# A change to a kernel

A Trainium2 kernel in raw Bass. Each change is traced through the code before it is run; then its result is given, and at the end why.

## The kernel

This version passes the check below. Parts that the changes do not touch are left out, as marked.

~~~python
from contextlib import ExitStack
import concourse.bass as bass
from concourse import mybir
ALU = mybir.AluOpType
ACT = mybir.ActivationFunctionType
AX = mybir.AxisListType.X
F32 = mybir.dt.float32
I32 = mybir.dt.int32
U32 = mybir.dt.uint32
BF16 = mybir.dt.bfloat16
P = 128
G = 5
NG = 5
K = G * NG
WIN = 128
TB = 7
# ... lines 17 to 23 stand in the diff
    R = w_rel.shape[0]
    A = edge_attr.shape[1]
    S = E // (P * K)
    NT = -(-N // P)
    NN = NT * P
    FULL = N // P
    PART = N - FULL * P
    WB = P // WD
    UB = WB // WU
    NP = NT // 2
    HW = NT * WD
    RUNS = E // GRAIN
# ... lines 36 to 42 stand in the diff
    NB = NT // TB
    CNT = D
    M0 = D + 1 + A
    HALF = R * D // 2
    assert S * P * K == E and NB * TB == NT and NB % 2 == 0 and HALF == 512
    assert FULL == NT - 1 and S <= P and WIN == P and NT % 2 == 0 and WD == 2 and 2 * NODE_BITS < 32
    FP, FR = 125, RUNS // 125
    HC = 5
    assert FP * FR == RUNS and FR % (2 * HC) == 0
# ... lines 52 to 62 left out
    full_at = [unit_slot(b, UB - 1) for b in range(NT)]
# ... lines 64 to 66 left out
    mid_at = []
    for n in range(NB):
# ... lines 69 to 72 left out
        at = {"x1a": free_from(shift_at[n] + 1, 1)}
        at["x1b"] = free_from(at["x1a"] + 2, 1)
        at["sq"] = at["x1b"] + 2
        at["std"] = at["sq"] + 1
        at["norm"] = at["std"] + 1
        at["h"] = at["norm"] + 1
        at["hTa"] = free_from(at["h"] + 1, 1)
        at["hTb"] = free_from(at["hTa"] + 2, 1)
        at["pend"] = at["hTb"] + 2
        at["basea"] = free_from(at["hTb"] + 2, 2)
        at["baseb"] = free_from(at["basea"] + 3, 2)
        at["split"] = at["baseb"] + 3
        at["done"] = at["split"] + 2
        mid_at.append(at)
    bank_uses = sorted([(turn_at[m], "turn", m) for m in range(NP)]
# ... lines 88 to 109 stand in the diff
    runs = nc.dram_tensor("edge_runs", (RUNS, P), I32, kind="Internal").ap()
    counts = [nc.dram_tensor(f"counts{h}", (NT // 2 * P, NT * P), BF16, kind="Internal").ap() for h in range(2)]
    with ExitStack() as ctx:
        def sb(name, shape, dt=F32):
            return ctx.enter_context(nc.sbuf_tensor(name, shape, dt))
        def sem(name):
            return ctx.enter_context(nc.semaphore(name))
        SUMC = NN + WIN
        arena = sb("arena", [P, 2 * SUMC + 3 * NT * D // 2])
        sum0, sum1, work = arena[:, 0:SUMC], arena[:, SUMC:2 * SUMC], arena[:, 2 * SUMC:]
        x_sb = sb("x_sb", [P, NT, D])
        idx, rel, last = (work[:, i * S * K:(i + 1) * S * K].rearrange("p (s k) -> p s k", k=K) for i in range(3))
# ... lines 122 to 150 left out
        IN_BATCH = 11
# ... lines 152 to 155 left out
        red = batch[:, 0:4 * D].rearrange("p (b d) -> p b d", b=4)
        inv_cnt = sb("inv_cnt", [P, NT])
# ... lines 158 to 185 left out
        wrel_flat = wrel[:, :, :].rearrange("p r d -> p (r d)")
        erows = wrel_flat[:, 0:P].bitcast(I32)
        keys = wrel_flat[:, 2 * P:4 * P].rearrange("p (q e) -> p q e", q=2)
        etmp = wrel_flat[:, 4 * P:6 * P].bitcast(I32).rearrange("p (q e) -> p q e", q=2)
        cand, cand_e, cand_col = (wrel_flat[:, i * P:(i + 1) * P] for i in range(3))
        kcol = wrel_flat[:, 6 * P:8 * P].rearrange("p (q w) -> p q w", q=2)
        o = NT * P
        cblk = arena[:, 0:o].bitcast(BF16).rearrange("p (b t n) -> p b t n", b=2, t=NT)
        cblk_f = arena[:, 0:o].bitcast(BF16).rearrange("p (b c) -> p b c", b=2)
        sums2 = [arena[:, o + q * ROOM:o + (q + 1) * ROOM] for q in range(2)]
        o += 2 * ROOM
# ... lines 197 to 207 stand in the diff
        ps_t = ps[:, 0:4, :].rearrange("p (b q) c -> p b (q c)", b=2)
        ps_r = ps[:, 4:8, :].rearrange("p (b q) c -> p b q c", b=2)
        s_idx = sem("s_idx")
        s_typ = sem("s_typ")
# ... lines 212 to 250 left out
        s_add = sem("s_add")
        def family(prefix, names):
            return {n: sem(f"{prefix}_{n}") for n in names}
        NSTEPS = 6
        NORM = ["sum", "cen", "sq", "var", "std", "rstd", "norm"]
        FA = family("table", NORM + ["hT", "relu", "rows", "actout", "dveout"])
        FB = family("mid", NORM + ["cols", "sumT", "x1", "cnt", "inv", "h", "hT", "back", "sign", "bias", "base",
                                   "y", "yhi", "xbase", "res1", "ymid", "ylow", "bank", "evicted", "mean", "pend"])
# ... lines 259 to 265 stand in the diff
        cloaded = [sem(f"cloaded{q}") for q in range(PLACES)]
        tstored = [sem(f"tstored{b}") for b in range(TB)]
        ystored = [sem(f"ystored{b}") for b in range(2)]
        LY = [family(f"ly{n}", ["free", "staged", "oh", "win", "acc", "attr", "attr_used"]) for n in range(2)]
        got = [[sem(f"got{n}_{g}") for g in range(NG)] for n in range(2)]
# ... lines 271 to 274 left out
        attrv = edge_attr.rearrange("(s p k) a -> s p (k a)", p=P, k=K)
        MOST = S * -(-N // WIN)
        def edges(v):
            return v.rearrange("(s p k) -> p s k", p=P, k=K)
# ... lines 279 to 284 left out
        def for_steps(eng, body, before=None, need_first=False):
            with eng.Fori(0, S) as s:
                t0 = eng.value_load(steps[0:1, bass.ds(s, 1), 0], min_val=0, max_val=MOST)
                t1 = eng.value_load(steps[0:1, bass.ds(s, 1), 1], min_val=1, max_val=MOST)
                first = None
                if need_first:
                    first = eng.value_load(steps[0:1, bass.ds(s, 1), 2], min_val=0, max_val=N - 1)
# ... lines 292 to 303 left out
        def counts_of(b, t0, t1):
            return counts[b % 2][b // 2 * P:(b // 2 + 1) * P, t0 * P:t1 * P]
        def stores_of(b):
            return b // 2 * 16
        def added(s):
            return 1 + s + 2 * batch_of[s]
        def summed(n):
            return 1 + ready[n] + 2 * n
        def bank_free(eng, kind, i):
            if bank_use[kind, i] > 0:
                eng.wait_ge(FB["evicted"], bank_use[kind, i])
        def bank_full(eng, kind, i):
            eng.wait_ge(FB["bank"], bank_use[kind, i] + 1)
        def bank_evicted(eng, kind, i):
            eng.wait_ge(FB["evicted"], bank_use[kind, i] + 1)
# ... lines 319 to 324 left out
        def sum_cols(n, r0, r1, t0, t1):
            return sums2[n % 2][r0:r1, t0 * P:t1 * P]
        def bank_cols(r, t0, t1, c0, c1):
            return ps[0:r, 7, :].rearrange("p (t c) -> p t c", c=P)[:, 0:t1 - t0, c0:c1]
# ... lines 329 to 332 left out
        def node_cols(v, r0, r1, n):
            return v[r0:r1, bass.ds(n * TB * P, TB * P)].rearrange("r (t p) -> r t p", p=P)
        def tile_cols(b, h, c):
            return ps[:, 4 * b + 2 * h:4 * b + 2 * h + 2, :].rearrange("p q c -> p (q c)")[:, 0:TB * P].rearrange(
# ... lines 337 to 345 stand in the diff
            for k in range(g * G, g * G + G):
                pool.indirect_dma_start(
                    msg[:, k, 0:D], None, table,
                    bass.IndirectOffsetOnAxis(ap=istage[:, k:k + 1].bitcast(U32), axis=0)).then_inc(got[g], 16)
        def product_group(pe, ly, got, rows, t, g, bank=0, attr_by_act=False):
            pe.wait_ge(got[g], (t + 1) * (16 * G))
            pe.wait_ge(ly["oh"], t * NG + (g + 1))
            if attr_by_act:
                pe.wait_ge(ly["attr_used"], t * NG + (g + 2))
            for k in range(g * G, g * G + G):
                mm = pe.matmul(ps[0:rows, bank, 0:WIN], msg[:, k, 0:rows], onehot[:, k, :],
                               start=(k == 0), stop=(k == K - 1))
            mm.then_inc(ly["free"], 1)
        def stage_group(ly, s, t, g, eng, copy):
            eng.wait_ge(ly["free"], t * NG + (g + 1))
            copy(istage[:, g * G:g * G + G], slots(idx, s, g)).then_inc(ly["staged"], 1)
        def window_group(dve, ly, rows, s, t, g, attr_by_act=False):
            dve.wait_ge(ly["free"], t * NG + (g + 1))
            if rows > D and not attr_by_act:
                if g == 0:
                    dve.wait_ge(ly["attr"], (t + 1) * 16)
                nc.vector.tensor_tensor(
                    msg[:, g * G:g * G + G, D + 1:M0], attr[:, g * G:g * G + G, :],
                    slots(last, s, g).unsqueeze(2).broadcast_to([P, G, A]), ALU.mult).then_inc(ly["attr_used"], 1)
# ... lines 370 to 372 left out
            ins.then_inc(ly["oh"], 1)
        def add_window(dve, ly, sums, rows, t, at, bank=0):
            dve.wait_ge(ly["free"], t * NG + 2 * NG)
            dve.wait_ge(ly["acc"], t + 1)
            acc = sums[0:rows, bass.ds(at, WIN)]
            nc.vector.tensor_tensor(acc, acc, ps[0:rows, bank, 0:WIN], ALU.add).then_inc(ly["acc"], 1)
        def windows(dve, ly, sums, rows):
# ... lines 380 to 382 left out
            def step(s, t, t0, first):
# ... lines 384 to 387 left out
                dve.wait_ge(ly["oh"], t * NG + NG)
                nc.vector.tensor_scalar(iota_w[:, :], iota_w[:, :], float(WIN), None, ALU.add).then_inc(ly["win"], 1)
# ... lines 390 to 395 left out
        def to_superblocks(dve, own, each, clear):
            nc.vector.memset(clear, 0.0).then_inc(own, 1)
            nc.vector.tensor_scalar(edge0, icol[:, :], float(K), float(-P * K), ALU.mult, ALU.add).then_inc(own, 1)
            def before(s, t0):
                dve.wait_ge(own, find_count(s, t0, each, -BEFORE_STEPS))
                nc.vector.tensor_copy(iota_w[:, :], iota[:, :]).then_inc(own, 1)
                nc.vector.tensor_scalar(edge0, edge0, float(P * K), None, ALU.add).then_inc(own, 1)
            return before
        def window_edges(dve, own, each, s, t):
# ... lines 405 to 410 left out
            nc.vector.tensor_scalar(iota_w[:, :], iota_w[:, :], float(WIN), None, ALU.add).then_inc(own, 1)
# ... lines 412 to 485 left out
                nc.vector.tensor_reduce(stat[:, h, 0, :], xin, AX, ALU.add).then_inc(f["sum"], 1)
# ... lines 487 to 522 left out
        def _(pool):
# ... lines 524 to 537 left out
            nc.gpsimd.tensor_tensor(idx, idx, typ_i, ALU.add).then_inc(s_rowno, 1)
# ... lines 539 to 544 left out
            def gather_runs(m):
                pool.wait_ge(FK["staged"], m + 1)
# ... lines 547 to 558 left out
            with pool.Else():
                nc.gpsimd.memset(sum0, 0.0).then_inc(LY[0]["acc"], 1)
# ... lines 561 to 566 left out
        def _(sp):
            sp.dma_start(dst_f, dst.rearrange("(p c g) -> p c g", p=FP, g=GRAIN)).then_inc(s_dstf, 16)
            sp.dma_start(idx, edges(src)).then_inc(s_idx, 16)
            sp.dma_start(x_sb[:, 0:FULL], xv).then_inc(s_x, 16)
# ... lines 571 to 573 left out
            sp.dma_start(x_sb[0:PART, FULL], x[FULL * P:N, :]).then_inc(s_x, 16)
# ... lines 575 to 587 left out
            def load_attr(s, t, t0=None, first=None):
                sp.wait_ge(LY[0]["attr_used"], t * NG + 1)
                sp.dma_start(attr[:, :, :].rearrange("p k a -> p (k a)"),
                             attrv[bass.ds(s, 1)].rearrange("s p c -> (s p) c")).then_inc(LY[0]["attr"], 16)
            sp.wait_ge(s_plan, 1)
            dense = is_dense(sp)
            def store_counts(b):
                sp.wait_ge(FU["out"], (b + 1) * UB)
                if b >= 2:
                    sp.wait_ge(cstored[b % 2], stores_of(b))
                sp.dma_start(counts_of(b, early[b] * TB, NT),
                             cblk_f[:, b % 2, early[b] * TB * P:]).then_inc(cstored[b % 2], 16)
            def load_piece(i):
                b, t0, t1 = pieces[i]
                if i < WORK_PLACES:
# ... lines 603 to 622 stand in the diff
                for i in range(WORK_PLACES, len(pieces)):
                    load_piece(i)
            with sp.Else():
                for_steps(sp, load_attr)
                def store_y(n, h):
# ... lines 628 to 630 left out
                sp.wait_ge(FB["ylow"], NB)
# ... lines 632 to 636 left out
        def _(act):
# ... lines 638 to 671 left out
            act.wait_ge(s_rowno, 2)
            act.wait_ge(s_edges, 3)
            def write_unit(b, u):
                h = b % 2
# ... lines 676 to 686 stand in the diff
                for k in range(g * G, g * G + G):
                    mark = last[:, s:s + 1, k:k + 1].rearrange("p s k -> p (s k)")
                    ins = nc.scalar.activation(msg[:, k, D + 1:M0], attr[:, k, :], ACT.Copy, scale=mark)
                ins.then_inc(LY[0]["attr_used"], 1)
            def put_back_half(n, half):
                t0, t1 = half_tiles(half)
                bank_full(act, "hT" + half, n)
                count = sum_cols(n, CNT, CNT + 1, t0, t1)
                nc.scalar.activation(count, count, ACT.Sign).then_inc(FB["sign"], 1)
                nc.scalar.copy(sum_cols(n, 0, D, t0, t1).rearrange("p (t c) -> p t c", c=P),
                               bank_cols(D, t0, t1, 0, P)).then_inc(FB["evicted"], 1)
            def take_y_half(n, half):
                t0, t1 = half_tiles(half)
                bank_full(act, "base" + half, n)
                act.wait_ge(FB["norm"], n + 1)
                if has_pend(n):
                    act.wait_ge(FB["pend"], pends(n))
                nc.scalar.copy(mcen[:, t0:t1], bank_cols(P, t0, t1, D, 2 * D)).then_inc(FB["y"], 1)
                nc.scalar.copy(y3d[:, n * TB + t0:n * TB + t1, 0:D],
                               bank_cols(P, t0, t1, D, 2 * D)).then_inc(FB["y"], 1)
            def mid_slot(c):
                for n in range(NB):
                    at = mid_at[n]
# ... lines 710 to 721 left out
            with act.If(dense > 0):
# ... lines 723 to 740 left out
                for j in range(NB - 1):
                    act.wait_ge(FC["res"], (j + 1) * TB)
                    act.dma_start(outv[:, j * TB:(j + 1) * TB, :], x_sb[:, j * TB:(j + 1) * TB, :]).then_inc(s_sent[0], 16)
                act.wait_ge(FC["res"], FULL)
                act.dma_start(outv[:, LATE:FULL, :], x_sb[:, LATE:FULL, :]).then_inc(s_sent[0], 16)
                act.wait_ge(FC["res"], NT)
                act.dma_start(out[FULL * P:N, :], x_sb[0:PART, FULL]).then_inc(s_sent[0], 16)
                act.wait_ge(s_sent[0], 16 * (NB + 1))
            with act.Else():
# ... lines 750 to 776 left out
                act.wait_ge(FC["res"], NB)
                act.dma_start(outv, x_sb[:, 0:FULL, :]).then_inc(s_sent[1], 16)
                act.wait_ge(s_sent[1], 16)
                act.dma_start(out[FULL * P:N, :], x_sb[0:PART, FULL]).then_inc(s_out, 16)
                act.wait_ge(s_out, 16)
        @block.tensor
        def _(pe):
            def hist_step(c, q, first=False, end=False):
                pe.wait_ge(s_hoh, c + 1)
                for k in range(HC):
                    mm = pe.matmul(ps[:, 7, 0:NP], hoh[:, q, k, 0:P], hoh[:, q, k, P:P + NP],
                                   start=(k == 0 and first), stop=(k == HC - 1 and end))
                mm.then_inc(s_hmm, 1)
# ... lines 790 to 815 left out
            def rel_rows(n, h):
                pe.wait_ge(FA["relu"], n + 1)
                for t in range(TB):
# ... lines 819 to 821 left out
                    for q in range(2):
                        bank, half = ps[:, 4 + 2 * ((h + t) % 2) + q, :], slice(q * HALF, (q + 1) * HALF)
                        mm = pe.matmul(bank, hTs[q * D:(q + 1) * D, h, t, :], wrel_flat[q * D:(q + 1) * D, half],
                                       start=True, stop=True)
                    mm.then_inc(FA["rows"], 1)
            def table_batch(n, h):
# ... lines 828 to 831 left out
                for t in range(TB):
                    mm = pe.transpose(tile_cols(0, h, P)[:, t, :], twice[:, h, t].rearrange("p q d -> p (q d)"),
                                      ident[:, :])
                mm.then_inc(FA["hT"], 1)
                if n_from(n, 1):
                    rel_rows(n - 1, 1 - h)
            batches(pe, table_batch)
            rel_rows(NB - 1, 1)
# ... lines 840 to 850 stand in the diff
                bank_free(pe, "turn", m)
                pe.nop(nofuse=True)
                pe.transpose(ps[:, 7, 0:P], keys[:, 0, :], ident[:, :])
                pe.transpose(ps[:, 7, P:2 * P], keys[:, 1, :], ident[:, :]).then_inc(FB["bank"], 1)
            def mid_slot(c):
                for n in range(NB):
                    for half in "ab":
                        t0, t1 = half_tiles(half)
                        if c == mid_at[n]["x1" + half]:
                            pe.wait_ge(s_add, summed(n))
                            bank_free(pe, "x1" + half, n)
                            pe.nop(nofuse=True)
                            for t in range(t0, t1):
                                mm = pe.transpose(bank_cols(P, t0, t1, 0, M0)[:, t - t0, :],
                                                  sum_cols(n, 0, M0, t, t + 1), ident[0:M0, 0:M0])
                            mm.then_inc(FB["bank"], 1)
                        if c == mid_at[n]["hT" + half]:
# ... lines 868 to 870 left out
                            for t in range(t0, t1):
                                mm = pe.transpose(bank_cols(D, t0, t1, 0, P)[:, t - t0, :], msqr[:, t, :], ident[:, :])
                            mm.then_inc(FB["bank"], 1)
                        if c == mid_at[n]["base" + half]:
                            bank_free(pe, "base" + half, n)
                            bank_evicted(pe, "hT" + half, n)
                            pe.wait_ge(FB["sign"], 2 * n + ("ab".index(half) + 1))
                            pe.nop(nofuse=True)
                            for t in range(t0, t1):
# ... lines 880 to 914 stand in the diff
                head = [(i, t) for i in range(N_HEAD) for t in range(*pieces[i][1:])]
                each = -(-len(head) // (LAST - SLOTS - 2))
                for c in range(LAST):
                    if c in turn_at:
                        turn_keys(turn_at.index(c))
                    mid_slot(c)
                    if c < SLOTS:
# ... lines 922 to 928 stand in the diff
                            pe.wait_ge(s_add, added(s - 2) + 1)
                        product_group(pe, LY[0], got[0], M0, s, c % NG, s % 2, attr_by_act=True)
                    if c >= SLOTS + 2:
                        for i, t in head[(c - SLOTS - 2) * each:(c - SLOTS - 1) * each]:
                            tail_matmul(i, t)
                pe.wait_ge(FB["ylow"], NB)
# ... lines 935 to 937 left out
            with pe.Else():
                find_last_products(pe)
                general_products(pe, LY[0], got[0], M0)
                def turn_h(n, h):
# ... lines 942 to 945 left out
                    for t in range(TB):
                        mm = pe.transpose(tile_cols(1, h, P)[0:D, t, :], sqr[:, h, t, :], ident[:, :])
                    mm.then_inc(FB["hT"], 1)
                    pe.wait_ge(FB["back"], n + 1)
                    pe.wait_ge(FB["sign"], n + 1)
                    for t in range(TB):
                        mm = pe.matmul(tile_cols(0, h, P)[:, t, :], cols0[0:M0, h, t, :],
                                       wcomb[0:M0].rearrange("f q d -> f (q d)"), start=True, stop=True)
                    mm.then_inc(FB["base"], 1)
                def mid_batch(n, h):
# ... lines 956 to 959 left out
                    for t in range(TB):
                        mm = pe.transpose(tile_cols(0, h, M0)[:, t, :], cols0[0:M0, h, t, :], ident[0:M0, 0:M0])
                    mm.then_inc(FB["sumT"], 1)
# ... lines 963 to 967 left out
                def turn_sums(n, h):
                    pe.wait_ge(FC["cols1"], n + 1)
                    pe.nop(nofuse=True)
                    for t in range(TB):
                        mm = pe.transpose(tile_cols(1, h, P)[:, t, 0:D], cols1[0:D, h, t, :], ident[0:D, 0:D])
                    mm.then_inc(FC["turned"], 1)
                batches(pe, turn_sums)
        @block.vector
        def _(dve):
# ... lines 977 to 981 left out
            nc.vector.memset(x_sb[:, FULL, :], 0.0).then_inc(s_xfill, 1)
# ... lines 983 to 1051 left out
            dve.sem_inc(LY[0]["free"], NG)
            dve.sem_inc(LY[0]["win"], 1)
            dve.sem_inc(LY[0]["attr_used"], 1)
# ... lines 1055 to 1078 left out
            def stage_runs(m):
                nc.vector.tensor_copy(bstage[:, :], bidx[:, bass.ds(m, 1)]).then_inc(FK["staged"], 1)
            def make_keys(m, k):
                if k == 0:
                    dve.wait_ge(got_runs, (m + 1) * 16)
                else:
                    dve.wait_ge(FK["own"], m * KEY_STEPS + k)
                if k == 0:
                    ins = nc.vector.tensor_single_scalar(etmp[:, 1], erows, (1 << NODE_BITS) - 1, ALU.bitwise_and)
                if k == 1:
                    ins = nc.vector.tensor_scalar(etmp[:, 0], etmp[:, 1], wbase[:, 0:1], None, ALU.subtract)
                if k == 2:
                    ins = nc.vector.tensor_scalar(etmp[:, 1], erows, NODE_BITS + P.bit_length() - 1,
                                                  WD.bit_length() - 1, ALU.arith_shift_right, ALU.arith_shift_left)
                if k == 3:
                    ins = nc.vector.tensor_tensor(keys[:, 0], etmp[:, 0], etmp[:, 1], ALU.add)
                if k == 4:
                    ins = nc.vector.tensor_single_scalar(etmp[:, 1], etmp[:, 0], WD.bit_length() - 1,
                                                         ALU.arith_shift_right)
                if k == 5:
                    ins = nc.vector.scalar_tensor_tensor(out=keys[:, 0], in0=etmp[:, 1], scalar=512.0, in1=keys[:, 0],
                                                         op0=ALU.mult, op1=ALU.add)
                if k == 6:
                    ins = nc.vector.tensor_scalar(etmp[:, 0], erows, NODE_BITS, P - 1, ALU.arith_shift_right,
                                                  ALU.bitwise_and)
                if k == 7:
                    ins = nc.vector.tensor_copy(keys[:, 1], etmp[:, 0])
                if k == 8:
                    ins = nc.vector.tensor_scalar(wbase[:, :], wbase[:, :], float(2 * P), None, ALU.add)
                ins.then_inc(FK["own"], 1)
                if k == KEY_STEPS - 1 and m + 1 < NP:
                    stage_runs(m + 1)
            def take_keys(m):
                bank_full(dve, "turn", m)
                if m >= 1:
                    dve.wait_ge(FU["onehots"], m * (2 * UB))
                nc.vector.tensor_copy(kcol, ps[:, 7, 0:2 * P].rearrange(
# ... lines 1116 to 1125 stand in the diff
            def add_superblock(s):
                n = batch_of[s]
                first = dve.value_load(steps[0:1, s:s + 1, 2], min_val=0, max_val=N - 1)
                at = nc.s_assert_within(
                    first - HOLD * n, 0, ROOM - WIN, skip_runtime_bounds_check_because=
                    "the plan takes this path only where each superblock starts within DRIFT nodes of its place")
                dve.wait_ge(LY[0]["free"], s * NG + 2 * NG)
                dve.wait_ge(s_add, added(s))
                acc = sums2[n % 2][0:M0, bass.ds(at, WIN)]
                nc.vector.tensor_tensor(acc, acc, ps[0:M0, s % 2, 0:WIN], ALU.add).then_inc(s_add, 1)
            def shift_sums(n):
                dve.wait_ge(s_add, summed(n))
                if n >= 1:
                    bank_full(dve, "baseb", n - 1)
                nc.vector.tensor_copy(sums2[(n + 1) % 2][0:M0, 0:ROOM - HOLD],
                                      sums2[n % 2][0:M0, HOLD:ROOM]).then_inc(s_add, 1)
                nc.vector.memset(sums2[(n + 1) % 2][0:M0, ROOM - HOLD:ROOM], 0.0).then_inc(s_add, 1)
            def x1_half(n, half):
                t0, t1 = half_tiles(half)
                bank_full(dve, "x1" + half, n)
                xt = x_sb[:, n * TB + t0:n * TB + t1, :]
                nc.vector.tensor_tensor(xt, xt, bank_cols(P, t0, t1, 0, D), ALU.add).then_inc(FB["x1"], 1)
                nc.vector.tensor_scalar(inv_cnt[:, n * TB + t0:n * TB + t1], bank_cols(P, t0, t1, 0, P)[:, :, CNT], 1.0,
                                        None, ALU.max).then_inc(FB["evicted"], 1)
            def center(n):
                xt = x_sb[:, n * TB:(n + 1) * TB, :]
                dve.wait_ge(FB["x1"], 2 * n + 2)
                nc.vector.tensor_reduce(stat[:, 0, 0, :], xt, AX, ALU.add).then_inc(FB["sum"], 1)
                dve.wait_ge(FB["sum"], n + 1)
                if n:
                    dve.wait_ge(FB["res1"], n)
                nc.vector.scalar_tensor_tensor(out=mcen, in0=spread(stat[:, 0, 0, :]), scalar=-1.0 / D, in1=xt,
                                               op0=ALU.mult, op1=ALU.add).then_inc(FB["cen"], 1)
            def variance(n):
                xt = x_sb[:, n * TB:(n + 1) * TB, :]
# ... lines 1161 to 1163 left out
                nc.vector.tensor_tensor(msqr, mcen, mcen, ALU.mult).then_inc(FB["sq"], 1)
                nc.vector.tensor_tensor(xt, xt, bl[:, :].unsqueeze(1).broadcast_to([P, TB, D]),
                                        ALU.add).then_inc(FB["bias"], 1)
                dve.wait_ge(FB["sq"], n + 1)
                nc.vector.tensor_reduce(stat[:, 0, 1, :], msqr, AX, ALU.add).then_inc(FB["var"], 1)
            def scale(n):
                cnt = inv_cnt[:, n * TB:(n + 1) * TB]
                dve.wait_ge(FB["std"], n + 1)
                nc.vector.reciprocal(stat[:, 0, 1, :], stat[:, 0, 2, :]).then_inc(FB["rstd"], 1)
                bank_evicted(dve, "x1b", n)
                nc.vector.reciprocal(cnt, cnt).then_inc(FB["inv"], 1)
                dve.wait_ge(FB["rstd"], n + 1)
                if n:
                    dve.wait_ge(FB["ylow"], n)
                nc.vector.tensor_tensor(mhb, mcen, spread(stat[:, 0, 1, :]), ALU.mult).then_inc(FB["norm"], 1)
            def add_pend(n):
                b0, b1 = max(n * TB, first_early), (n + 1) * TB
                part = mhb[:, b0 - n * TB:TB]
# ... lines 1182 to 1188 stand in the diff
                xt = x_sb[:, b0:b1, :]
                nc.vector.tensor_tensor(xt, xt, part, ALU.add).then_inc(FB["pend"], 1)
            def base_half(n, half):
                t0, t1 = half_tiles(half)
                bank_full(dve, "base" + half, n)
                dve.wait_ge(FB["y"], 4 * n + 2 * ("ab".index(half) + 1))
                dve.wait_ge(FB["bias"], n + 1)
                if has_pend(n):
                    dve.wait_ge(FB["pend"], pends(n))
                xt = x_sb[:, n * TB + t0:n * TB + t1, :]
                nc.vector.tensor_tensor(xt, xt, bank_cols(P, t0, t1, 0, D), ALU.add).then_inc(FB["evicted"], 1)
            def split_first(n):
                part = y3d[:, n * TB:(n + 1) * TB, :]
                dve.wait_ge(FB["y"], 4 * n + 4)
                if has_pend(n):
                    dve.wait_ge(FB["pend"], pends(n))
# ... lines 1205 to 1209 left out
            def split_second(n):
                part = y3d[:, n * TB:(n + 1) * TB, :]
                dve.wait_ge(FB["ymid"], n + 1)
                nc.vector.tensor_tensor(part[:, :, 2 * D:3 * D], mhb, part[:, :, D:2 * D],
                                        ALU.subtract).then_inc(FB["ylow"], 1)
            def mid_slot(c):
                for n in range(NB):
                    at = mid_at[n]
# ... lines 1218 to 1222 left out
                    if c == at["x1b"] + 1:
                        center(n)
                    if c == at["sq"]:
                        variance(n)
                    if c == at["norm"]:
                        scale(n)
                    if c == at["pend"] and has_pend(n):
                        add_pend(n)
                    for half in "ab":
                        if c == at["base" + half] + 2:
                            base_half(n, half)
                    if c == at["split"]:
# ... lines 1235 to 1249 stand in the diff
                nc.vector.scalar_tensor_tensor(out=xt, in0=red[:, b % 4], scalar=inv_cnt[:, b:b + 1], in1=xt,
                                               op0=ALU.mult, op1=ALU.add).then_inc(FC["res"], 1)
            dve.wait_ge(s_edges, 3)
            dve.wait_ge(s_rowno, 2)
            with dve.If(dense > 0):
# ... lines 1255 to 1257 left out
                nc.vector.memset(sums2[0][0:M0, :], 0.0).then_inc(s_add, 1)
                dve.wait_ge(s_ones, 1)
                for c in range(AHEAD):
                    window_group(dve, LY[0], M0, 0, 0, c, attr_by_act=True)
                for c in range(LAST):
                    if c % NG == 1 and NG < c <= SLOTS + 1:
                        add_superblock(c // NG - 1)
                    mid_slot(c)
                    s, g = (c + AHEAD) // NG, (c + AHEAD) % NG
                    if s < S:
                        window_group(dve, LY[0], M0, s, s, g, attr_by_act=True)
                    if c < SLOTS:
# ... lines 1270 to 1283 stand in the diff
                for b in range(TB):
                    dve.wait_ge(tstored[b], 16 * NB)
                dve.wait_ge(s_ones, 1)
                find_last(dve)
                mark_last(dve)
                nc.vector.memset(sum1[:, :], 0.0).then_inc(LY[1]["acc"], 1)
                windows(dve, LY[0], sum0, M0)
                n_steps = dve.value_load(steps[0:1, S - 1:S, 1], min_val=1, max_val=MOST)
                dve.wait_ge(LY[0]["acc"], n_steps + 1)
                dve.sem_inc(s_end, 1)
                def split_y(n, h, k):
                    part = y3[:, bass.ds(n * TB, TB), :]
                    if k == 0:
                        dve.wait_ge(FB["y"], n + 1)
                        dve.wait_ge(FB["yhi"], n + 1)
                        nc.vector.tensor_tensor(tiles(x_sb, n), tiles(x_sb, n), tile_cols(0, h, P)[:, :, 0:D],
                                                ALU.add).then_inc(FB["xbase"], 1)
# ... lines 1301 to 1305 left out
                    if k == 3:
                        dve.wait_ge(FB["ymid"], n + 1)
                        nc.vector.tensor_tensor(part[:, :, 2 * D:3 * D], hb[:, h], part[:, :, D:2 * D],
                                                ALU.subtract).then_inc(FB["ylow"], 1)
                def mid_batch(n, h):
                    dve.wait_ge(FB["sumT"], n + 1)
                    sums = tile_cols(0, h, M0)
                    nc.vector.tensor_tensor(tiles(x_sb, n), tiles(x_sb, n), sums[:, :, 0:D], ALU.add).then_inc(FB["x1"], 1)
# ... lines 1314 to 1318 left out
                    for k in range(NSTEPS):
# ... lines 1320 to 1326 left out
                        if k == 3:
                            nc.vector.tensor_tensor(tiles(x_sb, n), tiles(x_sb, n), bl[:, :].unsqueeze(1).broadcast_to(
                                [P, TB, D]), ALU.add).then_inc(FB["bias"], 1)
# ... lines 1330 to 1333 left out
                nc.vector.reciprocal(inv_cnt[:, :], inv_cnt[:, :]).then_inc(FB["inv"], 1)
# ... lines 1335 to 1341 left out
                dve.sem_inc(LY[1]["free"], NG)
                dve.sem_inc(LY[1]["win"], 1)
                windows(dve, LY[1], sum1, D)
                n_steps = dve.value_load(steps[0:1, S - 1:S, 1], min_val=1, max_val=MOST)
                dve.wait_ge(LY[1]["acc"], n_steps + 1)
                def results(n, h):
                    dve.wait_ge(FC["turned"], n + 1)
# ... lines 1349 to 1351 left out
                    nc.vector.tensor_tensor(tiles(x_sb, n), tiles(x_sb, n), sqr[:, h], ALU.add).then_inc(FC["res"], 1)
# ... lines 1353 to 1358 left out
def kernel(**inputs):
# ... lines 1360 to 1366 left out
    for name in names:
        a = np.ascontiguousarray(inputs[name])
        arrays[f"in_{name}"] = a
        args.append(nc.dram_tensor(f"in_{name}", a.shape, mybir.dt.from_np(a.dtype), kind="ExternalInput").ap())
# ... lines 1371 to 1374 left out
~~~

## The check

Each version is built for the chip and then run in the instruction-level simulator with its race detector on. The run must end, and the outputs must be finite and agree with the reference within bounds. A version can fail by a data race, a semaphore race, a deadlock, NaN or inf, wrong values, a read of memory that it has not written, or a refusal by the build. The simulator fills memory that was never written with NaN and refuses most reads of bytes that still belong to an earlier tile.

## Change 1, to the kernel above

~~~diff
--- before.py
+++ after.py
@@ -17,7 +17,8 @@
 EPS = 1e-5
 WD = 2
 GRAIN = 16
-WU = 4
+WU = 2
+WINS = 16
 def gnn_two_layers(nc, x, src, dst, edge_attr, edge_type, w_rel, w_l, b_l, w_r, w_e, b_e, out):
     N, D = x.shape
     E = src.shape[0]
@@ -36,7 +37,8 @@
     NODE_BITS = (N - 1).bit_length()
     MAXRUN = RUNS - P // GRAIN
     AHEAD = 3
-    RUNS_AT, KEY_STEPS = 8, 9
+    RUNS_AT, KEY_STEPS = 16, 9
+    RING, UNIT_BANKS = WINS // WU, (2, 3, 4)
     SLOTS = S * NG
     UNITS = (NT + 2) * UB
     BANK_TILES = 4
@@ -88,22 +90,65 @@
                        + [(mid_at[n][k], k, n) for n in range(NB) for k in ("x1a", "x1b", "hTa", "hTb", "basea", "baseb")])
     bank_use = {(k, i): order for order, (c, k, i) in enumerate(bank_uses)}
     LAST = mid_at[NB - 1]["done"]
-    SPREAD = 5
     early = [sum(mid_at[n]["done"] <= full_at[b] + 1 for n in range(NB)) for b in range(NT)]
     first_early = min(b for b in range(NT) if early[b])
     assert all(early[b] for b in range(first_early, NT)) and max(early) < NB
-    for b in range(first_early, NT):
-        assert full_at[b] + SPREAD + 1 < mid_at[b // TB]["pend"] and mid_at[early[b] - 1]["done"] <= full_at[b] + 1
+    EACH, MOST_TILES, ROOM_TILES, STORE_SLOTS, LOAD_SLOTS = 20, 28, TB, 4, 3
+    ROOMS, ROOM_SB = 6, -(-ROOM_TILES * P // K)
+    HEAD, HEAD_WHOLE = 5, 3
+    done = [0] * NT
+    mults = []
+    mults_at = [[] for c in range(LAST)]
+    early_mult = {}
+    for c in range(LAST):
+        left = EACH
+        while left:
+            if not mults or mults[-1]["at"] == mults[-1]["t1"]:
+                if len(mults) >= 2 and mults[-2]["end"] + 2 > c:
+                    break
+                b = first_early + len(early_mult)
+                if b < NT and c > full_at[b]:
+                    mults.append({"b": b, "t0": 0, "at": 0, "t1": early[b] * TB, "early": True})
+                    early_mult[b] = len(mults) - 1
+                else:
+                    known = sum(mid_at[n]["done"] <= c for n in range(NB)) * TB
+                    least = 3 * TB if c < SLOTS - 65 else 2 * TB if c < SLOTS - 20 else TB
+                    can = [b for b in range(HEAD_WHOLE, NT) if c >= full_at[b] + STORE_SLOTS + LOAD_SLOTS
+                           and c > mid_at[b // TB]["split"] and (b < first_early or b in early_mult)
+                           and known - done[b] >= least]
+                    if not can or not ROOM_SB * NG + LOAD_SLOTS <= c < SLOTS - AHEAD - 2:
+                        break
+                    b = max(can, key=lambda b: (min(known - done[b], MOST_TILES), -b))
+                    mults.append({"b": b, "t0": done[b], "at": done[b], "t1": min(known, done[b] + MOST_TILES),
+                                  "early": False})
+            m = mults[-1]
+            n = min(left, m["t1"] - m["at"])
+            mults_at[c].append((len(mults) - 1, m["at"], m["at"] + n))
+            left -= n
+            m["at"] += n
+            if m["at"] == m["t1"]:
+                m["end"] = c
+                done[m["b"]] = m["t1"]
+    for b, k in early_mult.items():
+        assert full_at[b] < mults[k]["end"] <= full_at[b] + 6 and mults[k]["end"] + 1 < mid_at[b // TB]["pend"]
+    late_mults = [k for k, m in enumerate(mults) if not m["early"]]
+    late_pieces = [(k, t) for k in late_mults for t in range(mults[k]["t0"], mults[k]["t1"], ROOM_TILES)]
+    late_piece = {piece: i for i, piece in enumerate(late_pieces)}
+    late_load_at = [[] for c in range(SLOTS)]
+    for c in range(LAST):
+        for k, t0, t1 in mults_at[c]:
+            for t in range(t0, t1):
+                if (k, t) in late_piece:
+                    late_load_at[c - LOAD_SLOTS].append(late_piece[k, t])
     PIECE = NT // 2
     LATE = (NB - 1) * TB
-    HEAD = 3
-    cuts = [[c for c in (early[b] * TB, PIECE, LATE if b < HEAD else NT) if c >= early[b] * TB] for b in range(NT)]
+    cuts = [[c for c in (done[b], PIECE, LATE if b < HEAD else NT) if c >= done[b]] for b in range(NT)]
     pieces = [(b, t0, t1) for b in range(HEAD) for t0, t1 in zip(cuts[b], cuts[b][1:]) if t0 < t1]
     N_HEAD = len(pieces)
     pieces += [(b, LATE, NT) for b in range(HEAD)]
     pieces += [(b, t0, t1) for b in range(HEAD, NT) for t0, t1 in zip(cuts[b], cuts[b][1:]) if t0 < t1]
     last_piece = [max(i for i, piece in enumerate(pieces) if piece[0] == b) for b in range(NT)]
-    PLACES, WORK_PLACES = 7, 3
+    PLACES, WORK_PLACES, TAIL_BANKS = 7, 3, (2, 3, 4, 0, 1)
     table0 = nc.dram_tensor("rel_table", (NN * R, D), F32, kind="Internal").ap()
     table1 = nc.dram_tensor("y_table", (NN, D), F32, kind="Internal").ap()
     ends = nc.dram_tensor("edge_ends", (E,), I32, kind="Internal").ap()
@@ -197,11 +242,14 @@
         y3d = arena[:, o:o + NT * 3 * D // 2].bitcast(BF16).rearrange("p (t c) -> p t c", t=NT)
         pend = arena[:, o:o + NT * 3 * D // 2].rearrange("p (t c) -> p t c", t=NT)[:, :, 0:D]
         o += NT * 3 * D // 2
-        IN_ARENA = 4 * WU - IN_BATCH
+        IN_ARENA = WINS - IN_BATCH
         assert o + IN_ARENA * WIN_F <= 2 * SUMC
         wins = [arena[:, o + i * WIN_F:o + (i + 1) * WIN_F].bitcast(BF16) for i in range(IN_ARENA)]
         wins += [batch[:, MID + i * WIN_F:MID + (i + 1) * WIN_F].bitcast(BF16) for i in range(IN_BATCH)]
         oh_lo, oh_hi = [v[:, 0:P] for v in wins], [v[:, P:P + HW] for v in wins]
+        rooms = [work[:, i * S * K + h * ROOM_TILES * P // 2:i * S * K + (h + 1) * ROOM_TILES * P // 2].bitcast(BF16)
+                 .rearrange("p (t n) -> p t n", n=P) for h in range(2) for i in range(3)]
+        red2 = wrel_flat[:, P:2 * P].rearrange("p (b d) -> p b d", b=2)
         places = [work[:, i * PIECE * P // 2:(i + 1) * PIECE * P // 2].bitcast(BF16) for i in range(WORK_PLACES)]
         places += [cblk_f[:, h, i * PIECE * P:(i + 1) * PIECE * P] for h in range(2) for i in range(2)]
         ps = ctx.enter_context(nc.psum_tensor("ps", [P, 8, 512], F32))
@@ -259,7 +307,8 @@
         FC = family("fin", ["cols1", "turned", "mean", "res"])
         FK = family("keys", ["staged", "own"])
         FU = family("unit", ["onehots", "done", "out"])
-        FE = family("early", ["done", "parts"])
+        FE = family("mult", ["done", "parts", "piece", "res"])
+        roomed = [sem(f"roomed{q}") for q in range(ROOMS)]
         FT = family("tail", ["piece"])
         got_runs = sem("got_runs")
         cstored = [sem(f"cstored{h}") for h in range(2)]
@@ -337,9 +386,19 @@
                 "p (t c) -> p t c", c=P)[:, :, 0:c]
         def spread(v):
             return v.unsqueeze(2).broadcast_to([P, TB, D])
-        def unit_cols(u):
-            q = 2 + 2 * (u % 2)
-            return ps[:, q:q + 2, :].rearrange("p b (w c) -> p (b w) c", w=2)[:, :, 0:HW]
+        def unit_cols(b, u):
+            q = UNIT_BANKS[(b * UB + u) % len(UNIT_BANKS)]
+            return ps[:, q, :].rearrange("p (w c) -> p w c", w=WU)[:, :, 0:HW]
+        def mult_bank(k):
+            return ps[:, 5 + k % 2, 0:3 * D]
+        def room_read(eng, i):
+            k, t = late_pieces[i]
+            if t + ROOM_TILES >= mults[k]["t1"]:
+                eng.wait_ge(FE["done"], k + 1)
+            else:
+                eng.wait_ge(FE["piece"], i + 1 - sum(j < k for j in late_mults))
+        def tail_bank(b):
+            return ps[:, TAIL_BANKS[b % len(TAIL_BANKS)], 0:3 * D]
         def gather_group(pool, ly, got, table, t, g):
             pool.wait_ge(ly["staged"], t * NG + (g + 1))
             pool.nop(nofuse=True)
@@ -603,20 +662,36 @@
                     sp.wait_ge(LY[0]["staged"], SLOTS)
                     sp.wait_ge(LY[0]["attr_used"], SLOTS + 1)
                     sp.wait_ge(LY[0]["oh"], SLOTS)
+                    room_read(sp, len(late_pieces) - 1)
                 elif i < PLACES:
                     h = (i - WORK_PLACES) // 2
                     sp.wait_ge(cstored[h], NT // 2 * 16)
-                    sp.wait_ge(FE["done"], NT - 2 + h - first_early + 1)
+                    sp.wait_ge(FE["done"], early_mult[NT - 2 + h] + 1)
                 else:
                     sp.wait_ge(FT["piece"], i - PLACES + 1)
                 sp.dma_start(places[i % PLACES][:, 0:(t1 - t0) * P],
                              counts_of(b, t0, t1)).then_inc(cloaded[i % PLACES], 16)
+            def load_room(i):
+                k, t0 = late_pieces[i]
+                b, t1 = mults[k]["b"], min(t0 + ROOM_TILES, mults[k]["t1"])
+                sp.wait_ge(cstored[b % 2], stores_of(b) + 16)
+                if i < ROOMS:
+                    sp.wait_ge(LY[0]["staged"], ROOM_SB * NG)
+                    sp.wait_ge(LY[0]["attr_used"], ROOM_SB * NG + 1)
+                    sp.wait_ge(LY[0]["oh"], ROOM_SB * NG)
+                else:
+                    room_read(sp, i - ROOMS)
+                sp.dma_start(rooms[i % ROOMS][:, 0:t1 - t0, :].rearrange("p t n -> p (t n)"),
+                             counts_of(b, t0, t1)).then_inc(roomed[i % ROOMS], 16)
             with sp.If(dense > 0):
                 for c in range(-NG, SLOTS):
                     if c % NG == 1 and c // NG + 1 < S:
                         load_attr(c // NG + 1, c // NG + 1)
                     if c in full_at:
                         store_counts(full_at.index(c))
+                    if c >= 0:
+                        for i in late_load_at[c]:
+                            load_room(i)
                     if c == SLOTS - AHEAD:
                         for i in range(WORK_PLACES):
                             load_piece(i)
@@ -676,11 +751,11 @@
                 if u == 0 and b >= 2:
                     act.wait_ge(cstored[h], stores_of(b))
                     if b - 2 >= first_early:
-                        act.wait_ge(FE["done"], b - 2 - first_early + 1)
+                        act.wait_ge(FE["done"], early_mult[b - 2] + 1)
                 act.wait_ge(FU["done"], b * UB + (u + 1))
                 nc.scalar.copy(
                     cblk[:, h, :, u * WU * WD:(u + 1) * WU * WD].rearrange("p t (w d) -> p w t d", d=WD),
-                    unit_cols(u).rearrange("p w (t d) -> p w t d", d=WD)).then_inc(FU["out"], 1)
+                    unit_cols(b, u).rearrange("p w (t d) -> p w t d", d=WD)).then_inc(FU["out"], 1)
             def attr_group(s, g):
                 if g == 0:
                     act.wait_ge(LY[0]["attr"], (s + 1) * 16)
@@ -840,11 +915,11 @@
             dense = is_dense(pe)
             def count_unit(b, u):
                 pe.wait_ge(FU["onehots"], b * UB + (u + 1))
-                if b >= 1 or u >= 2:
-                    pe.wait_ge(FU["out"], b * UB + (u - 1))
+                if b * UB + u >= len(UNIT_BANKS):
+                    pe.wait_ge(FU["out"], b * UB + u - len(UNIT_BANKS) + 1)
                 for w in range(WU):
-                    i = u % 4 * WU + w
-                    mm = pe.matmul(unit_cols(u)[:, w, :], oh_lo[i], oh_hi[i], start=True, stop=True)
+                    i = u % RING * WU + w
+                    mm = pe.matmul(unit_cols(b, u)[:, w, :], oh_lo[i], oh_hi[i], start=True, stop=True)
                 mm.then_inc(FU["done"], 1)
             def turn_keys(m):
                 pe.wait_ge(FK["own"], (m + 1) * KEY_STEPS)
@@ -880,35 +955,42 @@
                                 mm = pe.matmul(bank_cols(P, t0, t1, 0, P)[:, t - t0, :], sum_cols(n, 0, M0, t, t + 1),
                                                wcomb[0:M0].rearrange("f q d -> f (q d)"), start=True, stop=True)
                             mm.then_inc(FB["bank"], 1)
-            def early_slot(c):
-                for b in range(first_early, NT):
-                    k, ts = c - full_at[b] - 1, early[b] * TB
-                    if not 0 <= k < SPREAD:
-                        continue
-                    if k == 0:
-                        pe.wait_ge(FU["out"], (b + 1) * UB)
-                        pe.wait_ge(FB["ylow"], early[b])
-                        if b > first_early:
-                            pe.wait_ge(FE["parts"], b - first_early)
-                    for t in range(k * ts // SPREAD, (k + 1) * ts // SPREAD):
-                        mm = pe.matmul(ps[:, 6, 0:3 * D], cblk[:, b % 2, t, :], y3d[:, t, :],
-                                       start=(t == 0), stop=(t == ts - 1))
-                    if k == SPREAD - 1:
-                        mm.then_inc(FE["done"], 1)
+            def mult_slot(c):
+                for k, ta, tb in mults_at[c]:
+                    m = mults[k]
+                    b = m["b"]
+                    if ta == m["t0"]:
+                        pe.wait_ge(FB["ylow"], m["t1"] // TB)
+                        if m["early"]:
+                            pe.wait_ge(FU["out"], (b + 1) * UB)
+                        if k >= 2:
+                            pe.wait_ge(FE["parts"], k - 1)
+                    for t in range(ta, tb):
+                        if m["early"]:
+                            weights = cblk[:, b % 2, t, :]
+                        else:
+                            q = (t - m["t0"]) % ROOM_TILES
+                            i = late_piece[k, t - q]
+                            if q == 0:
+                                pe.wait_ge(roomed[i % ROOMS], (i // ROOMS + 1) * 16)
+                            weights = rooms[i % ROOMS][:, q, :]
+                        mm = pe.matmul(mult_bank(k), weights, y3d[:, t, :], start=(t == m["t0"]), stop=(t == m["t1"] - 1))
+                        if t == m["t1"] - 1:
+                            mm.then_inc(FE["done"], 1)
+                        elif not m["early"] and q == ROOM_TILES - 1:
+                            mm.then_inc(FE["piece"], 1)
             def tail_matmul(i, t):
                 b, t0, t1 = pieces[i]
-                first, last_one = t == early[b] * TB, t == NT - 1
-                if first:
+                if t == done[b]:
                     pe.wait_ge(FU["out"], NT * UB)
-                    if b >= 4:
-                        pe.wait_ge(FC["mean"], b - 3)
+                    pe.wait_ge(s_add, added(S - 1) + 1)
+                    if b >= len(TAIL_BANKS):
+                        pe.wait_ge(FC["mean"], b - len(TAIL_BANKS) + 1)
                 if t == t0:
                     pe.wait_ge(cloaded[i % PLACES], (i // PLACES + 1) * 16)
-                    if t1 > LATE:
-                        pe.wait_ge(FB["ylow"], NB)
-                mm = pe.matmul(ps[:, 2 + b % 4, 0:3 * D],
-                               places[i % PLACES].rearrange("p (t n) -> p t n", n=P)[:, t - t0, :], y3d[:, t, :],
-                               start=first, stop=last_one)
+                    pe.wait_ge(FB["ylow"], -(-t1 // TB))
+                mm = pe.matmul(tail_bank(b), places[i % PLACES].rearrange("p (t n) -> p t n", n=P)[:, t - t0, :],
+                               y3d[:, t, :], start=(t == done[b]), stop=(t == NT - 1))
                 if t == t1 - 1:
                     mm.then_inc(FT["piece"], 1)
             with pe.If(dense > 0):
@@ -922,7 +1004,7 @@
                         for b, u in units_at[c]:
                             if b >= 0:
                                 count_unit(b, u)
-                    early_slot(c)
+                    mult_slot(c)
                     if c < SLOTS:
                         s = c // NG
                         if c % NG == 0 and s >= 2:
@@ -1116,10 +1198,10 @@
                     "p (q w) -> p q w", q=2)).then_inc(FB["evicted"], 1)
                 bank_evicted(dve, "turn", m)
             def unit_onehots(b, u):
-                if b >= 1 or u >= 4:
-                    dve.wait_ge(FU["done"], b * UB + (u - 3))
+                if b >= 1 or u >= RING:
+                    dve.wait_ge(FU["done"], b * UB + u - RING + 1)
                 for w in range(WU):
-                    c, i = b % 2 * WB + u * WU + w, u % 4 * WU + w
+                    c, i = b % 2 * WB + u * WU + w, u % RING * WU + w
                     nc.vector.tensor_scalar(oh_lo[i], iota_h[:, 0:P], kcol[:, 1, c:c + 1], None, ALU.is_equal)
                     ins = nc.vector.tensor_scalar(oh_hi[i], iota_h[:, :], kcol[:, 0, c:c + 1], None, ALU.is_equal)
                 ins.then_inc(FU["onehots"], 1)
@@ -1182,7 +1264,7 @@
                 dve.wait_ge(FB["h"], n + 1)
                 dve.wait_ge(FB["inv"], n + 1)
                 dve.wait_ge(FB["bias"], n + 1)
-                dve.wait_ge(FE["parts"], b1 - first_early)
+                dve.wait_ge(FE["parts"], early_mult[b1 - 1] + 1)
                 nc.vector.tensor_tensor(part, pend[:, b0:b1, :], inv_cnt[:, b0:b1].unsqueeze(2).broadcast_to(
                     [P, b1 - b0, D]), ALU.mult).then_inc(FB["mean"], 1)
                 dve.wait_ge(FB["mean"], pends(n))
@@ -1235,15 +1317,28 @@
                         split_first(n)
                     if c == at["split"] + 1:
                         split_second(n)
-            def early_result(b):
-                dve.wait_ge(FE["done"], b - first_early + 1)
-                nc.vector.tensor_reduce(pend[:, b, :], ps[:, 6, 0:3 * D].rearrange("p (q d) -> p d q", q=3), AX,
-                                        ALU.add).then_inc(FE["parts"], 1)
+            def mult_result(k):
+                m = mults[k]
+                b = m["b"]
+                dve.wait_ge(FE["done"], k + 1)
+                three = mult_bank(k).rearrange("p (q d) -> p d q", q=3)
+                if m["early"]:
+                    nc.vector.tensor_reduce(pend[:, b, :], three, AX, ALU.add).then_inc(FE["parts"], 1)
+                    return
+                i = late_mults.index(k)
+                if i >= 2:
+                    dve.wait_ge(FE["res"], i - 1)
+                nc.vector.tensor_reduce(red2[:, i % 2], three, AX, ALU.add).then_inc(FE["parts"], 1)
+                dve.wait_ge(FE["parts"], k + 1)
+                bank_evicted(dve, "baseb", b // TB)
+                xt = x_sb[:, b, :]
+                nc.vector.scalar_tensor_tensor(out=xt, in0=red2[:, i % 2], scalar=inv_cnt[:, b:b + 1], in1=xt,
+                                               op0=ALU.mult, op1=ALU.add).then_inc(FE["res"], 1)
             def tail_result(b):
                 dve.wait_ge(FT["piece"], last_piece[b] + 1)
                 if b >= 4:
                     dve.wait_ge(FC["res"], b - 3)
-                nc.vector.tensor_reduce(red[:, b % 4], ps[:, 2 + b % 4, 0:3 * D].rearrange("p (q d) -> p d q", q=3), AX,
+                nc.vector.tensor_reduce(red[:, b % 4], tail_bank(b).rearrange("p (q d) -> p d q", q=3), AX,
                                         ALU.add).then_inc(FC["mean"], 1)
                 dve.wait_ge(FC["mean"], b + 1)
                 xt = x_sb[:, b, :]
@@ -1270,14 +1365,16 @@
                         for b, u in units_at[c]:
                             if b >= 0:
                                 unit_onehots(b, u)
-                            if u < KEY_STEPS and b % 2 == 1 and b + 1 < NT:
-                                make_keys((b + 1) // 2, u)
+                            if u % 2 == 0 and u // 2 < KEY_STEPS and b % 2 == 1 and b + 1 < NT:
+                                make_keys((b + 1) // 2, u // 2)
                             if u == UB - 1 and b % 2 == 1 and b + 1 < NT:
                                 take_keys((b + 1) // 2)
-                    if c - SPREAD - 1 in full_at and full_at.index(c - SPREAD - 1) >= first_early:
-                        early_result(full_at.index(c - SPREAD - 1))
+                    for k, m in enumerate(mults):
+                        if c == m["end"] + 1:
+                            mult_result(k)
                 bank_evicted(dve, "baseb", NB - 1)
                 dve.wait_ge(FB["ylow"], NB)
+                dve.wait_ge(FE["res"], len(late_mults))
                 for b in range(NT):
                     tail_result(b)
             with dve.Else():
~~~

### Trace

1. Hunks in order.
 - WU 4→2, WINS=16. RUNS_AT becomes 16, RING=8, UNIT_BANKS (2,3,4).
 - A build-time list `mults` replaces the SPREAD schedule, with EACH=20 tiles a slot. HEAD is 5 and TAIL_BANKS (2,3,4,0,1).
 - `rooms` (six in `work`), `red2` (in `wrel_flat`) and `roomed` are new, and FE gains `piece` and `res`.
 - `unit_cols` uses one bank per unit, `mult_bank` uses banks 5/6, and `room_read` and `tail_bank` are new.
 - SP gets `load_room`. ACT `write_unit` waits on `early_mult`. PE gets new `count_unit`, `mult_slot` and `tail_matmul`.
 - DVE `unit_onehots`, key pacing, `add_pend`, `mult_result` and `tail_result` change.

2. Ring and banks. UB = 64/2 = 32. Unit g = b*32+u writes windows i = u%8*2+w, 0..15, and `IN_ARENA` = 16-11 = 5 as before (4*4-11). DVE reuses an entry after `done` >= g-7, which is unit g-8 complete. PE reuses bank g%3 after `out` >= g-2, which is unit g-3 copied. Two 256-column windows fill one 2 KiB bank, both with `start=True` and neither accumulating, so a cleared bit costs nothing. The counts are right.

3. Keys. Steps 0..8 now run at u = 0,2,..,16, so `stage_runs` comes at u=16, matching RUNS_AT=16 (before: step 8 at u=8, RUNS_AT=8). The lines that set `turn_at` are left out, so nothing is concluded there.

4. Rooms. ROOM_TILES*P/2 = 448 words, two per region = 896, and ROOM_SB = ceil(896/25) = 36 superblocks = 900 columns. `load_room` waits for `staged` 180, `attr_used` 181 (it starts at 1) and `oh` 180, the counters for groups 0..179 of idx, last and rel. Reuse waits `room_read(i-6)`. A piece that ends its mult uses `done`, others `piece`, with count i+1 less the earlier late mults, each of which has one uncounted final piece. For example, with a first late mult of 28 tiles, pieces 0,1,2 would give `piece` 1,2,3, and piece 3 would wait `done`. The count agrees.

5. Can SP block on `room_read` in a cycle? Six rooms hold 42 tiles, while three slots may take 60. SP at c-3 may then wait for PE slots up to about c-2. PE there needs the attr load for superblock c//5, issued at slot 5*(c//5)-4, at most c-4, already past. No cycle from that load.

6. DRAM source. `load_room` waits `cstored` >= stores_of(b)+16, which is this block's store. The store begins at early[b]*TB and late tiles start at done[b], not lower. `work` places wait `room_read` of the last room, and PE queue order covers the earlier rooms.

7. `red2` takes `wrel_flat` columns P..2P; erows is 0..P and keys start at 2P, so there is no overlap with these. `mult_result` waits `FE["parts"]` k+1 before reading red2, and `res` i-1 before overwriting it. x_sb waits `baseb` evicted.

8. Tail. b=0..4 hold five banks. b=5 waits `mean` >= 1, i.e. bank 2 read. Banks 0/1 wait `added(S-1)+1`, units wait NT*UB. With done[b] <= LATE a piece is at most PIECE long. The counts close.

9. Now the cross-engine order round `write_unit(b,0)`. ACT waits `FE["done"], early_mult[b - 2] + 1`. PE at unit (b,3) needs `FU["out"]` >= b*32+1, that is, ACT's copy of (b,0). Within a slot PE runs its `count_unit` calls, then `mult_slot(c)`. So the early mult of b-2 must end in a slot strictly before the slot of unit (b,3). The assert allows `<= full_at[b] + 6`. Is +6 too late?

10. Sizes are not printed, but constraints narrow them: NT a multiple of 14, 3 regions of S*K in `work`, S<=128. A fitting case is NT=98, S=100, SLOTS=500. UNITS = 100*32 = 3200, so if spread over the slots, 6.4 units a slot and 5 slots a block. Then full_at[b-2] = 5j+4, and units (b,0..6) lie in slot 5j+10 = full+6. The old early work ended at full+5 with unit (b,2) at full+6: consistent with a passing kernel at one slot's margin.

11. Does `mults` reach +6? An early mult of 84 tiles (early=12) beginning at full+1 takes 20,20,20,20,4 and ends at full+5, leaving 16. A late mult may start in that slot: `mults[-2]` ended about full+1, and the backlog is large. The next block's full is that same slot, call it F. At F+1 any late remainder (up to 12) is finished, then the next start tests `mults[-2]["end"] + 2 > c`: the early mult ended at F, F+2 > F+1, so break. The next early mult starts at F+2, does 80 by F+5 and 4 at F+6. It ends at F+6, and the assert accepts it.

12. At F+6 PE comes to unit (b,3) first: it waits for ACT's (b,0). ACT waits for `done` of the mult whose last four matmuls stand later in PE's own queue. No other line increments that `done`. This is a cycle: PE → ACT → PE. Early=11 (77 tiles) still fits by F+5, so the cycle needs the last blocks with 12 batches done, b up to NT-3, before `SLOTS - AHEAD - 2` stops late starts.

13. Condition: `unit_slot` is left out, so the five-slot period is an inference from sizes; a longer period would leave room.

14. Weighing. Ring, rooms, tail banks and counters close. The riskiest place is the relaxed end slot, full+6, against units counted before `mult_slot`; it would stop PE and ACT on every schedule where it occurs. The forecast is a deadlock near the end of the superblock loop, with doubt from the unseen slot formula.

Verdict before the run: it deadlocks (chance of passing: 42 in 100).

### Result

The version passed the check.

## Why change 1 passed

A near version deadlocked:

~~~text
DeadlockException: Deadlock detected!
simulate(): machine quiescent with 64 timeline(s) still parked — deadlock:
  core 0 I-11728: parked on SemWait { wait: SyncWait { sync_type: semaphore, id: 194, ant_name: Some("mult_piece"), wait_mode: sem_ge_imm, wait_value: Some(13), wait_reg: None }, receive_overhead_ns: 0 }
  core 0 I-17154: parked on SemWait { wait: SyncWait { sync_type: semaphore, id: 190, ant_name: Some("unit_done"), wait_mode: sem_ge_imm, wait_value: Some(941), wait_reg: None }, receive_overhead_ns: 8 }
[cut]
~~~

From that version to this one:

~~~diff
--- before.py
+++ after.py
@@ -392,4 +392,10 @@
         def mult_bank(k):
             return ps[:, 5 + k % 2, 0:3 * D]
+        def room_read(eng, i):
+            k, t = late_pieces[i]
+            if t + ROOM_TILES >= mults[k]["t1"]:
+                eng.wait_ge(FE["done"], k + 1)
+            else:
+                eng.wait_ge(FE["piece"], i + 1 - sum(j < k for j in late_mults))
         def tail_bank(b):
             return ps[:, TAIL_BANKS[b % len(TAIL_BANKS)], 0:3 * D]
@@ -657,5 +663,5 @@
                     sp.wait_ge(LY[0]["attr_used"], SLOTS + 1)
                     sp.wait_ge(LY[0]["oh"], SLOTS)
-                    sp.wait_ge(FE["piece"], len(late_pieces))
+                    room_read(sp, len(late_pieces) - 1)
                 elif i < PLACES:
                     h = (i - WORK_PLACES) // 2
@@ -675,5 +681,5 @@
                     sp.wait_ge(LY[0]["oh"], ROOM_SB * NG)
                 else:
-                    sp.wait_ge(FE["piece"], i - ROOMS + 1)
+                    room_read(sp, i - ROOMS)
                 sp.dma_start(rooms[i % ROOMS][:, 0:t1 - t0, :].rearrange("p t n -> p (t n)"),
                              counts_of(b, t0, t1)).then_inc(roomed[i % ROOMS], 16)
~~~

The easiest place to break is room reuse on the sync queue. In `mult_slot` a matmul gives either `FE["done"]` or `FE["piece"]`: the branch `if t == m["t1"] - 1` takes the increment, so a late mult's final piece never raises `piece`. `room_read` follows this. A final piece waits `FE["done"], k + 1`; any other waits `i + 1 - sum(j < k for j in late_mults)`, leaving out one uncounted final piece per earlier late mult. The targets equal the increments given.

The near version has the same `mult_slot` but waited `FE["piece"], i - ROOMS + 1`, and at the end `len(late_pieces)`. Each finished late mult puts the counter one further behind, so a wait soon asks for a piece of a later mult. That mult's loads stand behind the wait in the sync queue, so they never issue.

The message fits: I-11728 is parked on `mult_piece` at 13. With ROOMS = 6, the printed form `i - ROOMS + 1` gives 13 at i = 18, likely that load. The `unit_done` 941 wait is likely downstream: nothing in the three hunks touches it, and with UB = 32 it is 29*32 + 13.

The deciding rule comes from the code: a wait's target must count only increments that are actually given. The message agrees.

On a chip. No chip run of this version is shown, and a pass in the simulator leaves that open.

The trace in hindsight. Step 11 went wrong, on the sizes chosen in step 10: "A fitting case is NT=98, S=100, SLOTS=500". It assumed 84-tile early mults, a late mult starting in exactly the slot that ended the previous early one, and a five-slot period. From these it built a case that ends at full+6, which `mults[k]["end"] <= full_at[b] + 6` accepts. That assert is only an upper bound, and no printed line shows that the check's schedule reaches it. The printed lines show a conditional risk, as step 13 admits, yet step 14 made it the forecast. Step 12's waits are quoted correctly; the pass shows that the cycle does not arise at the check's sizes.

Step 4 did reach the real risk and closed it correctly: the final piece waits `done`, the others a reduced `piece` count.

Step 5 tested only the attr load behind a blocked sync queue. The count stores stand there too; `store_counts` comes before `load_room` within an iteration, so stores up to that slot are already issued.

To carry over. When a loop gives its last trip's increment to another semaphore, recount every wait target against the increments actually given. A bound in an assert is not evidence that the schedule reaches it.
